# A change to a kernel

A Trainium2 kernel in raw Bass. Each change is traced through the code before it is run; then its result is given, and at the end why.

## The inputs

The reference program's inputs, by name, type and shape:

~~~text
x: float32 [8, 56, 128]
ctx_512: float32 [8, 1500, 64]
L0_attn_Wq: float32 [128, 128]
L0_attn_bq: float32 [128]
L0_attn_Wk: float32 [128, 128]
L0_attn_bk: float32 [128]
L0_attn_Wv: float32 [128, 128]
L0_attn_bv: float32 [128]
L0_attn_Wo: float32 [128, 128]
L0_attn_bo: float32 [128]
L0_xattn_ln1_g: float32 [128]
L0_xattn_ln1_b: float32 [128]
L0_xattn_ln2_g: float32 [128]
L0_xattn_ln2_b: float32 [128]
L0_xattn_a1_wq: float32 [16, 128, 32]
L0_xattn_a1_wk: float32 [16, 128, 32]
L0_xattn_a1_wv: float32 [16, 128, 32]
L0_xattn_a1_li1_w: float32 [512, 128]
L0_xattn_a1_li1_b: float32 [128]
L0_xattn_a1_lnx_g: float32 [128]
L0_xattn_a1_lnx_b: float32 [128]
L0_xattn_a1_lny_g: float32 [128]
L0_xattn_a1_lny_b: float32 [128]
L0_xattn_a1_ln3_g: float32 [128]
L0_xattn_a1_ln3_b: float32 [128]
L0_xattn_a1_li2_w: float32 [128, 512]
L0_xattn_a1_li2_b: float32 [512]
L0_xattn_a1_li3_w: float32 [512, 128]
L0_xattn_a1_li3_b: float32 [128]
L0_xattn_a2_wq: float32 [16, 128, 32]
L0_xattn_a2_wk: float32 [16, 64, 32]
L0_xattn_a2_wv: float32 [16, 64, 32]
L0_xattn_a2_li1_w: float32 [512, 128]
L0_xattn_a2_li1_b: float32 [128]
L0_xattn_a2_lnx_g: float32 [128]
L0_xattn_a2_lnx_b: float32 [128]
L0_xattn_a2_lny_g: float32 [64]
L0_xattn_a2_lny_b: float32 [64]
L0_xattn_a2_ln3_g: float32 [128]
L0_xattn_a2_ln3_b: float32 [128]
L0_xattn_a2_li2_w: float32 [128, 512]
L0_xattn_a2_li2_b: float32 [512]
L0_xattn_a2_li3_w: float32 [512, 128]
L0_xattn_a2_li3_b: float32 [128]
L0_ffn_weight: float32 [128, 128]
L0_ffn_bias: float32 [128]
L1_attn_conv_w: float32 [128, 4]
L1_attn_gate_w: float32 [128, 128]
L1_attn_gate_b: float32 [128]
L1_attn_mlp_up_w: float32 [512, 128]
L1_attn_mlp_up_b: float32 [512]
L1_attn_mlp_down_w: float32 [128, 512]
L1_attn_mlp_down_b: float32 [128]
L1_attn_state_in_w: float32 [512, 128]
L1_attn_state_out_w: float32 [128, 512]
L1_attn_state_decay_logit: float32 [4]
L1_attn_read_bits_w: float32 [18, 128]
L1_attn_write_bits_w: float32 [18, 128]
L1_attn_qkey_w: float32 [32, 128]
L1_attn_wkey_w: float32 [32, 128]
L1_attn_value_w: float32 [32, 128]
L1_attn_mem_out_w: float32 [128, 32]
L1_attn_write_gate_w: float32 [1, 128]
L1_attn_write_gate_b: float32 [1]
L1_attn_gate_long_w: float32 [1, 128]
L1_attn_gate_long_b: float32 [1]
L1_attn_gate_mem_w: float32 [1, 128]
L1_attn_gate_mem_b: float32 [1]
L1_xattn_Wq: float32 [128, 128]
L1_xattn_bq: float32 [128]
L1_xattn_Wk: float32 [64, 128]
L1_xattn_bk: float32 [128]
L1_xattn_Wv: float32 [64, 128]
L1_xattn_bv: float32 [128]
L1_xattn_Wo: float32 [128, 128]
L1_xattn_bo: float32 [128]
L1_ffn_gate_weight: float32 [8, 128]
L1_ffn_w_gate: float32 [8, 64, 128]
L1_ffn_w_up: float32 [8, 64, 128]
L1_ffn_w_down: float32 [8, 128, 64]
L1_ffn_ws_gate: float32 [128, 128]
L1_ffn_ws_up: float32 [128, 128]
L1_ffn_ws_down: float32 [128, 128]
~~~

## The kernel

This version passes the check below. Parts that the changes do not touch are left out, as marked.

~~~python
# ... lines 1 to 3 stand in the diff
F32 = mybir.dt.float32
BF16 = mybir.dt.bfloat16
I32 = mybir.dt.int32
ALU = mybir.AluOpType
ACT = mybir.ActivationFunctionType
X_AXIS = mybir.AxisListType.X
XY_AXES = mybir.AxisListType.XY
BATCH, SEQ, DM, CTX, CD = 8, 56, 128, 1500, 64
N = BATCH * SEQ
NP = N + 8
HEADS, TILES = 16, 4
PAIRS = BATCH // 2
CHUNKS, CP = 12, 125
ROWT = HEADS * SEQ // 128
TBLK, TB = 3, 500
HALF = N
# ... lines 20 to 24 left out
class Signal:
    def __init__(self, sem, products):
        self.sem, self.products, self.made = sem, products, 0
# ... lines 28 to 31 left out
    def count(self, product):
        return self.products.index(product) + 1
def build(nc, packs, where, ctx512, out):
    with ExitStack() as ctx:
# ... lines 36 to 41 left out
        params = {p: sb("w_" + p, list(a.shape)) for p, a in packs.items() if p != "fifth"}
        params["fifth"] = params["third"][:, 0:packs["fifth"].shape[1]]
        def par(name, lo=0, hi=None, rows=128):
            p, at, n = where[name]
            return params[p][0:rows, at + lo:at + (n if hi is None else hi)]
        def col(name, j=0, rows=128):
            return par(name, j, j + 1, rows)
        psum = ctx.enter_context(nc.psum_tensor("psum", [128, 8, 512], F32))
        def bank(b, n=512, rows=128):
            return psum[0:rows, b, 0:n]
        raw = sb("raw", [CP, BATCH * CHUNKS, CD])
        nrm = sb("nrm", [CP, BATCH * CHUNKS, CD])
        tokmem = sb("tok", [CP, 3, CHUNKS * 129 // 2])
# ... lines 55 to 72 left out
        qT = sb("qT", [128, TILES, NP])
# ... lines 74 to 76 left out
        qmem = qT[:, :, :].rearrange("p a b -> p (a b)")
        def spare(lo, shape, rows=128):
            n = shape[0] * (shape[1] if len(shape) > 1 else 1)
            v = qmem[0:rows, lo:lo + n]
# ... lines 81 to 83 left out
        class Region:
            def __init__(self):
                self.at = 0
            def take(self, shape, dt=F32, rows=128):
# ... lines 88 to 91 left out
                v = scratch[0:rows, self.at:self.at + words]
                self.at += words
                assert self.at <= SCRATCH, self.at
# ... lines 95 to 101 left out
        R = Region()
# ... lines 103 to 110 left out
        R = Region()
        CR = {}
        for i in range(2):
            CR["ya", i] = R.take([CTX], BF16)
            CR["yb", i] = R.take([CTX], BF16)
            CR["qa", i] = R.take([896], BF16)
            CR["qx", i] = R.take([896], BF16)
            CR["qb", i] = R.take([896], BF16)
        CR["p"] = R.take([RING, 896])
        CR["pl"] = R.take([RING, 896], BF16)
        usb = R.take([896])
        mxp = R.take([ROWT, TBLK])
        nmx = R.take([8], BF16)
        un = kT[:, 0, 0:ROWT * CD].rearrange("p (r d) -> p r d", d=CD)
        rec = R.take([8])
        def p_high(slot):
            return CR["p"][0:CP, slot, :].bitcast(BF16).rearrange("p (n two) -> p n two", two=2)[:, :, 1]
# ... lines 128 to 135 left out
        def y_ones_set(pool, done):
            for i in range(2):
                nc.gpsimd.memset(CR["yb", i][64:65, :], 1.0).then_inc(y_ones, 1)
# ... lines 139 to 143 left out
        def keep_warm(n, b=2, constant=None):
            constant = par("mean").bitcast(BF16) if constant is None else constant
            for _ in range(n):
                nc.tensor.matmul(bank(b, 256), constant[:, 0:128], constant, start=True, stop=True)
        def ln_pe(pe, k, x, ready, value):
# ... lines 149 to 153 left out
            if k:
                keep_warm(WARM)
            ln_mean(pe, k)
        def ln_mean(pe, k):
            pe.wait_ge(ln_sq, k + 1)
            nc.tensor.matmul(bank(1, N), par("mean"), sq[:, :], start=True, stop=True).then_inc(ln_var, 1)
            if k != 13:
                keep_warm(WARM2)
# ... lines 162 to 165 left out
        def ln_act(act, k, x=None, ready=None, value=0):
# ... lines 167 to 173 left out
            nc.scalar.activation(lv[:, :], bank(1, N), ACT.Ln,
                                 bias=col("eps", 0 if x is None else 1)).then_inc(ln_log, 1)
# ... lines 176 to 196 left out
        def attn0_pe(pe):
            pe.wait_ge(warm_set, 1)
            warm_up = sq[:, 0:128].bitcast(BF16)
            keep_warm(19, 0, warm_up)
            for name in "qk":
                if name == "q":
                    pe.wait_ge(loaded["first"], 16)
# ... lines 204 to 207 left out
            for p in range(PAIRS + 1):
                if p < PAIRS:
                    if p == 0:
                        pe.wait_ge(a0_dve.sem, a0_dve.count("k1"))
                    else:
                        keep_warm(16 if p == 1 else 0, 7, warm_up)
# ... lines 214 to 219 left out
                    if p == 0:
                        pe.wait_ge(a0_act.sem, a0_act.count("q3"))
                        pe.wait_ge(a0_dve.sem, a0_dve.count("k3"))
                        pe.wait_ge(pads_set, 1)
                    else:
                        keep_warm(WARM_A, 7)
                        pe.wait_ge(a0_dve.sem, a0_dve.count(f"s{p-1}"))
                    for h in range(HEADS):
                        j, r = h // 4, h % 4
                        for i in range(2):
                            b = 2 * p + i
                            mm = nc.tensor.matmul(psum[64 * i:64 * i + 64, 2 + r, 56 * j:56 * j + 56],
                                                  kT[32 * r:32 * r + 32, j, 56 * b:56 * b + 64],
                                                  qT[32 * r:32 * r + 32, j, 56 * b:56 * b + 56],
                                                  start=True, stop=True)
                    mm.then_inc(*a0_pe.done(f"s{p}"))
                if p:
                    g = p - 1
                    keep_warm(WARM_B, 7)
# ... lines 239 to 250 left out
            keep_warm(20, 7)
# ... lines 252 to 257 left out
        def attn0_act(act):
            for j in range(4):
                act.wait_ge(a0_pe.sem, a0_pe.count(f"q{j}"))
                nc.scalar.activation(qT[:, j, 0:N], bank(2 + j, N), ACT.Identity,
                                     bias=col("bq0", j)).then_inc(*a0_act.done(f"q{j}"))
            for p in pairs:
                act.wait_ge(a0_pe.sem, a0_pe.count(f"o{p}"))
                for i in range(2):
                    ins = nc.scalar.activation(
                        oT[:, :, 56 * (2 * p + i):56 * (2 * p + i) + 56],
                        bank(i, 224).rearrange("p (j t) -> p j t", t=56), ACT.Copy)
                ins.then_inc(*a0_act.done(f"o{p}"))
                context_square(act, p)
        def attn0_dve(dve):
# ... lines 272 to 276 left out
            for p in pairs:
# ... lines 278 to 280 left out
                for i in range(2):
                    ins = nc.vector.tensor_tensor(vS[64 * i:64 * i + 56, p, 0:512], psum[64 * i:64 * i + 56, 6, :],
                                                  par("bv0")[64 * i:64 * i + 56, :], ALU.add)
                ins.then_inc(*a0_dve.done(f"v{p}"))
# ... lines 285 to 298 left out
        def crows(g):
            return slice(24 * g, 24 * g + 24)
        def bc(ap, n):
            return ap.unsqueeze(len(ap.shape)).to_broadcast(list(ap.shape) + [n])
        def context_sum(dve, g):
            dve.wait_ge(raw_loaded[g], 32)
            nc.vector.tensor_reduce(csum[:, crows(g)], raw[:, crows(g), :], X_AXIS, ALU.add).then_inc(cx_sum, 1)
        def context_center(pool, g):
# ... lines 307 to 310 left out
            nc.gpsimd.tensor_tensor(nrm[:, crows(g), :], raw[:, crows(g), :], bc(csum[:, crows(g)], CD),
                                    ALU.subtract).then_inc(cx_cen, 1)
            pool.wait_ge(cx_cen, 2 * g + 2)
        def context_square(act, g):
# ... lines 315 to 317 left out
            nc.scalar.activation(csq[:, :, :], nrm[:, crows(g), :], ACT.Square).then_inc(cx_sq, 1)
# ... lines 319 to 321 left out
        def context_rstd(act):
            act.wait_ge(cx_var, 4)
            nc.scalar.activation(cvar[:, :], cvar[:, :], ACT.Ln, scale=1.0 / CD,
                                 bias=col("eps", 0, CP)).then_inc(cx_log, 1)
            act.wait_ge(cx_log, 1)
            nc.scalar.activation(crstd[:, :], cvar[:, :], ACT.Exp, scale=-0.5).then_inc(cx_rstd, 1)
        def context_scale(pool, step):
            g, k = step // 3, step % 3
            y = nrm[:, crows(g), :]
# ... lines 331 to 334 left out
            other = (bc(crstd[:, crows(g)], CD) if k == 0 else
                     par(("lnyg2", "lnyb2")[k - 1], rows=CP).unsqueeze(1).to_broadcast([CP, 24, CD]))
# ... lines 337 to 345 left out
        def self_pe(pe):
# ... lines 347 to 355 left out
            for p in pairs:
                pe.wait_ge(a1_act.sem, a1_act.count(f"q{p}"))
                for i in range(2):
                    b = 2 * p + i
                    for half in range(2):
                        mm = nc.tensor.matmul(psum[64 * half:64 * half + 64, 2 + p, 256 * i:256 * i + 256],
                                              yn[:, 56 * b:56 * b + 64], par("a1_wv", 256 * half, 256 * half + 256),
                                              start=True, stop=True)
                mm.then_inc(*a1_pe.done(f"v{p}"))
            def scores(p):
# ... lines 366 to 368 left out
                else:
                    keep_warm((0, 16, 24, 6)[p], 7)
                    pe.wait_ge(a1_dve.sem, a1_dve.count(f"sub{p-1}"))
                for h in range(HEADS):
                    j, r = h // 4, h % 4
                    for i in range(2):
                        b = 2 * p + i
                        mm = nc.tensor.matmul(psum[64 * i:64 * i + 64, 2 + r, 56 * j:56 * j + 56],
                                              qT[32 * r:32 * r + 32, j, 56 * b:56 * b + 64],
# ... lines 378 to 380 left out
            def turned(p):
                keep_warm((6, 30)[p == 3], 7)
# ... lines 383 to 385 left out
                for half in range(2):
                    for m in range(4 * half, 4 * half + 4):
                        mm = nc.tensor.transpose(psum[:, half, 128 * (m % 4):128 * (m % 4) + 128],
                                                 pr_[:, p % 2, 128 * m:128 * m + 128], par("ident"))
                    mm.then_inc(*a1_pe.done(f"t{p}{'ab'[half]}"))
            def outputs(p):
                keep_warm(WARM_D if p < PAIRS - 1 else 16, 7)
# ... lines 393 to 411 left out
        def value_half(half, p):
            v = vS[64 * half:64 * half + 64, p, :].rearrange("p (x s c) -> p x s c", x=16, s=2)
            return v[:, :, half, :], psum[64 * half:64 * half + 64, 2 + p, :].rearrange("p (x c) -> p x c", x=16)
        def self_act(act):
            for j in range(4):
                act.wait_ge(a1_pe.sem, a1_pe.count(f"q{j}"))
                nc.scalar.activation(qT[:, j, 0:N], bank(2 + j, N), ACT.Copy,
                                     scale=32.0 ** -0.5).then_inc(*a1_act.done(f"q{j}"))
            act.wait_ge(pads_set, 3)
            for p in pairs:
                act.wait_ge(a1_pe.sem, a1_pe.count(f"v{p}"))
                dst, src = value_half(0, p)
                nc.scalar.activation(dst, src, ACT.Copy).then_inc(*a1_act.done(f"v{p}"))
# ... lines 425 to 429 left out
            def output_copy(p):
                act.wait_ge(a1_pe.sem, a1_pe.count(f"o{p}"))
                nc.scalar.activation(oT[:, :, 112 * p:112 * p + 112],
                                     bank(6, 448).rearrange("p (j t) -> p j t", t=112),
                                     ACT.Copy).then_inc(*a1_act.done(f"o{p}"))
            exps(0)
            for p in pairs:
# ... lines 437 to 440 left out
                for half in range(2):
                    act.wait_ge(a1_pe.sem, a1_pe.count(f"t{p}{'ab'[half]}"))
                    ins = nc.scalar.activation(aT[:, 4 * half:4 * half + 4, :].rearrange("p a b -> p (a b)"),
                                               bank(half), ACT.Copy)
                ins.then_inc(*a1_act.done(f"t{p}"))
# ... lines 446 to 458 left out
        def self_dve(dve):
# ... lines 460 to 463 left out
            for p in pairs:
                dve.wait_ge(a1_pe.sem, a1_pe.count(f"v{p}"))
                dst, src = value_half(1, p)
                nc.vector.tensor_copy(dst, src).then_inc(*a1_dve.done(f"v{p}"))
            def scores_3d(p):
                return sc[:, p % 2, :].rearrange("p (r j t) -> p r j t", r=4, j=4)
            def subtract_max(p):
# ... lines 471 to 474 left out
                nc.vector.tensor_tensor(scores_3d(p), score_banks, bc(mx16.rearrange("p (r j) -> p r j", r=4), 56),
                                        ALU.subtract).then_inc(*a1_dve.done(f"sub{p}"))
# ... lines 477 to 494 left out
        class Mlp:
            def __init__(self, tag, k, proj=True):
                self.k = k
                self.pe = sig(tag + "_pe", ["proj"] * proj + [f"up{j}" for j in range(4)] + ["down"])
                self.act = sig(tag + "_act", [f"up{j}" for j in range(4)])
                self.dve = sig(tag + "_dve", ["xo", "hg", "h", "sum", "res"])
# ... lines 501 to 518 left out
            def run_act(self, act, bias, f, table):
                tables(table)
                for j in range(4):
                    act.wait_ge(self.pe.sem, self.pe.count(f"up{j}"))
                    nc.scalar.activation(hm[:, j, :], bank(2 + j, N), f,
                                         bias=col(bias, j)).then_inc(*self.act.done(f"up{j}"))
                tables(LN_EXP)
            def run_dve(self, dve, w, x, results):
# ... lines 527 to 529 left out
                dve.wait_ge(ln_rstd, self.k + 1)
                nc.vector.scalar_tensor_tensor(t2[:, 0:N], bank(0, N), col(w + "_ln3_g"), rstd[:, :], ALU.mult,
                                               ALU.mult).then_inc(*self.dve.done("hg"))
                dve.wait_ge(self.dve.sem, self.dve.count("hg"))
                nc.vector.tensor_scalar(xn[:, 0:N], t2[:, 0:N], col(w + "_ln3_b"), None,
                                        ALU.add).then_inc(*self.dve.done("h"))
                dve.wait_ge(self.dve.sem, self.dve.count("h"))
                nc.vector.tensor_tensor(t1[:, 0:N], xo[:, 0:N], x[:, 0:N], ALU.add).then_inc(*self.dve.done("sum"))
                dve.wait_ge(self.pe.sem, self.pe.count("down"))
                dve.wait_ge(self.dve.sem, self.dve.count("sum"))
                nc.vector.scalar_tensor_tensor(t1[:, 0:N], bank(6, N), col(w + "_li3_b"), t1[:, 0:N], ALU.add,
# ... lines 541 to 580 stand in the diff
            def freed(self, idx):
                return sum(u[0] not in "TN" for u, _ in self.order[:idx + 1])
            def wait_freed(self, eng, idx):
                u, b = self.order[idx]
                if u[0] == "T":
                    eng.wait_ge(self.y_set, 4 * b + 2 * u[1] + 2)
                elif u[0] == "N":
                    eng.wait_ge(self.mean_turned, 2 * b + u[1] + 1)
                else:
                    eng.wait_ge(self.aux_freed, self.freed(idx))
            def index(self, kind, k, b):
# ... lines 592 to 607 stand in the diff
                        mm = nc.tensor.transpose(yT_bank(B)[:, c, 0:CP], tok[b % 3][:, 6 * k + c, 0:128],
                                                 ident16[0:CP, 0:CP])
                elif kind == "M":
                    if k == 0:
                        pe.wait_ge(self.y_set, 4 * (b + 1))
                        pe.wait_ge(self.q_high, 2 * (b + 1))
# ... lines 614 to 621 stand in the diff
                    for r in range(4 * k, min(4 * k + 4, ROWT)):
                        mm = nc.tensor.matmul(psum[64:65, B, 128 * (r % 4):128 * (r % 4) + 128], nmx[:, r:r + 1],
                                              ident16[:, :], start=True, stop=True)
                elif kind == "N":
                    if k == 0:
                        pe.wait_ge(self.mean_set, b + 1)
                    for r in range(4 * k, min(4 * k + 4, ROWT)):
                        mm = nc.tensor.transpose(psum[0:64, B, 128 * (r % 4):128 * (r % 4) + 128], un[:, r, :],
                                                 par("ident"))
                else:
                    pe.wait_ge(self.mean_turned, 2 * b + 2)
# ... lines 633 to 639 stand in the diff
                on_pool = low_on_pool(n)
                count = sum(low_on_pool(m) == on_pool for m in range(n + 1))
                pe.wait_ge(self.low_pool if on_pool else self.low_dve, count)
# ... lines 643 to 653 stand in the diff
                        nc.tensor.matmul(psum[:, sums, 65 * r:65 * r + 65], rows, t[:, c, 64:129],
                                         start=(c == 0 and r == 0), stop=False, skip_group_check=True)
                        nc.tensor.matmul(psum[:, sums, 65 * r:65 * r + 64], rows, t[:, c, 0:64],
                                         start=False, stop=False, skip_group_check=True)
                else:
                    self.wait_low(pe, n)
                    for r in range(ROWT):
                        mm = nc.tensor.matmul(psum[:, sums, 65 * r:65 * r + 65],
                                              CR["pl"][0:CP, n % RING, 128 * r:128 * r + 128], t[:, c, 64:129],
                                              start=False, stop=(c == CHUNKS - 1), skip_group_check=True)
                    mm.then_inc(self.pv_done, 1)
            def tokens_pe(self, pe, ready):
                pe.wait_ge(*ready)
                for k, u in enumerate(FRONT[0:2]):
                    self.pe_unit(pe, u, k, 0)
# ... lines 669 to 679 stand in the diff
                        keep_warm(14)
                    if c == 0:
                        self.wait_freed(pe, self.index("A", 1, b))
                        pe.wait_ge(self.y_set, 4 * (b + 1))
                    S = 2 + 2 * (n % 2)
                    for lhs, rhs, rows in ((CR["ya", i], CR["qa", i], 128), (CR["yb", i], CR["qb", i], 65)):
                        for f in range(2):
                            mm = nc.tensor.matmul(bank(S + f, HALF, CP), lhs[0:rows, CP * c:CP * c + CP],
                                                  rhs[0:rows, HALF * f:HALF * f + HALF],
# ... lines 689 to 699 stand in the diff
                        self.pv(pe, n, half)
                for unit in self.last:
                    keep_warm(4, 2)
                    self.pe_unit(pe, *unit)
# ... lines 704 to 719 stand in the diff
                    for name, lo, hi in (("yb", 64, 128), ("ya", 0, 128)):
                        nc.scalar.activation(CR[name, i][0:hi - lo, cols].rearrange("p (c t) -> p c t", t=CP),
                                             yT_bank(B)[lo:hi, :, 0:CP], ACT.Copy).then_inc(self.y_set, 1)
                elif kind == "N":
                    act.wait_ge(self.aux_ready, idx + 1)
                    if k == 0 and b:
                        act.wait_ge(self.aux_ready, self.index("O", 0, b - 1) + 1)
                    lo, hi = (0, 512) if k == 0 else (512, 896)
                    nc.scalar.activation(usb[0:64, lo:hi], bank(B, hi - lo, 64), ACT.Copy).then_inc(self.mean_turned, 1)
            def tokens_act(self, act):
                for k, u in enumerate(FRONT[0:2]):
                    self.act_unit(act, u, k, 0)
            def run_act(self, act):
                for k, u in enumerate(FRONT[2:]):
                    self.act_unit(act, u, k + 2, 0)
                for n in range(CHUNKS * BATCH):
                    b, c = n // CHUNKS, n % CHUNKS
                    act.wait_ge(self.scores, n + 1)
                    if n >= RING:
                        act.wait_ge(self.pv_done, n - RING + 1)
# ... lines 740 to 746 stand in the diff
            def low_part(self, eng, ops, n, done):
                eng.wait_ge(self.probs, n + 1)
                if n >= RING:
                    eng.wait_ge(self.pv_done, n - RING + 1)
                ops.tensor_tensor(CR["pl"][0:CP, n % RING, :], CR["p"][0:CP, n % RING, :], p_high(n % RING),
# ... lines 752 to 758 stand in the diff
                    nc.vector.tensor_tensor(CR["qb", i][0:64, cols], bank(B, HALF, 64), CR["qa", i][0:64, cols],
                                            ALU.subtract).then_inc(self.aux_freed, 1)
                elif kind == "M":
                    dve.wait_ge(self.aux_ready, idx + 1)
                    r, t = k // TBLK, k % TBLK
                    nc.vector.tensor_reduce(mxp[:, r, t:t + 1], bank(B, TB), X_AXIS, ALU.max).then_inc(self.aux_freed, 1)
                    if k == 20:
                        dve.wait_ge(self.aux_freed, self.freed(idx))
                        nc.vector.tensor_reduce(nmx[:, 0:ROWT], mxp[:, :, :], X_AXIS, ALU.max,
                                                negate=True).then_inc(self.max_set, 1)
# ... lines 769 to 783 stand in the diff
                if b:
                    dve.wait_ge(self.aux_ready, self.index("N", 1, b - 1) + 1)
                nc.vector.tensor_tensor(un, sums[:, :, 0:64], bc(rec[:, 0:ROWT], 64), ALU.mult).then_inc(self.mean_set, 1)
            def run_dve(self, dve):
                for k, u in enumerate(FRONT):
# ... lines 789 to 795 stand in the diff
                        self.dve_unit(dve, *units.pop(0))
                    if not low_on_pool(n):
                        self.low_part(dve, nc.vector, n, self.low_dve)
                    for unit in units:
                        self.dve_unit(dve, *unit)
                self.mean(dve, BATCH - 1)
                for unit in self.last:
                    self.dve_unit(dve, *unit)
            def split_tokens(self, pool, b, k):
                i, lot = b % 3, slice(6 * k, 6 * k + 6)
                src = self.src[:, CHUNKS * b + 6 * k:CHUNKS * b + 6 * k + 6, :]
                nc.gpsimd.tensor_copy(tok[i][:, lot, 64:128], src).then_inc(self.tok_high, 1)
                pool.wait_ge(self.tok_high, 2 * b + k + 1)
                nc.gpsimd.tensor_tensor(tok[i][:, lot, 0:64], src, tok[i][:, lot, 64:128],
                                        ALU.subtract).then_inc(self.tok_set, 1)
            def run_pool(self, pool):
# ... lines 812 to 814 left out
                for n in range(CHUNKS * BATCH):
                    b, c = n // CHUNKS, n % CHUNKS
                    if low_on_pool(n):
                        self.low_part(pool, nc.gpsimd, n, self.low_pool)
                    if c in (1, 2) and b < BATCH - 2:
                        if b:
                            pool.wait_ge(self.pv_done, CHUNKS * b)
                        self.split_tokens(pool, b + 2, c - 1)
            def total_units(self):
                return self.freed(len(self.order) - 1)
        chain = sem("dve_chain")
        chained = [0]
        def link(dve, ins):
            chained[0] += 1
            ins.then_inc(chain, 1)
            dve.wait_ge(chain, chained[0])
        ln_b = sig("norms_b_dve", ["xb", "xn_g", "xn"])
        ln_c = sig("norms_c_dve", ["x2", "x3", "r3", "yr", "x4", "x5", "x6"])
        q2 = sig("q2_pe", [f"q{j}" for j in range(4)])
        q2_act = sig("q2_act", [f"q{j}" for j in range(4)])
# ... lines 835 to 842 stand in the diff
            pe.wait_ge(*ready)
            for j in range(4):
                nc.tensor.matmul(bank(2 + j, N), par(w, 128 * j, 128 * j + 128), x[:, 0:N],
                                 start=True, stop=True).then_inc(*s.done(f"q{j}"))
        def queries_act(act, scale, s, done, bias=None):
            for j in range(4):
                act.wait_ge(s.sem, s.count(f"q{j}"))
                nc.scalar.activation(qT[:, j, 0:N], bank(2 + j, N), ACT.Identity,
                                     bias=bqs[:, j:j + 1] if bias else 0.0, scale=scale).then_inc(*done.done(f"q{j}"))
        fp6_pe = sig("fp6_pe", ["wt", "xt", "xq", "out"])
        fp6_dve = sig("fp6_dve", ["w", "x", "sum"])
# ... lines 854 to 858 left out
        def quantize(dve, src, dst, rows, blocks):
            t, c, y = (f6[k].rearrange("p a b -> p (a b)")[0:rows, 0:32 * blocks].rearrange(
                "p (a b) -> p a b", b=32) for k in range(3))
            am, scl, inv = (am6[0:rows, k, 0:blocks] for k in range(3))
            link(dve, nc.vector.tensor_reduce(am, src, X_AXIS, ALU.max, apply_absolute_value=True))
            link(dve, nc.vector.tensor_scalar(scl, am, 1.0 / FP6_MAX, 1e-30, ALU.mult, ALU.max))
            link(dve, nc.vector.reciprocal(inv, scl))
            link(dve, nc.vector.tensor_tensor(t, src, bc(inv, 32), ALU.mult))
# ... lines 867 to 870 left out
            link(dve, nc.vector.tensor_tensor(t, y, t, ALU.subtract))
# ... lines 872 to 881 left out
        def fp6_weights_act(act):
            act.wait_ge(fp6_pe.sem, fp6_pe.count("wt"))
            nc.scalar.activation(wT6[:, :], bank(7, 128), ACT.Copy).then_inc(*fp6_act.done("wt"))
        def fp6_pe_run(pe):
# ... lines 886 to 890 left out
            keep_warm(WARM_F, 5)
# ... lines 892 to 898 left out
        def fp6_act_run(act):
            act.wait_ge(fp6_pe.sem, fp6_pe.count("xq"))
            nc.scalar.activation(t2[:, 0:N], bank(3, N), ACT.Copy).then_inc(*fp6_act.done("xq"))
# ... lines 902 to 916 left out
        R = Region()
        xp = R.take([BATCH, SEQ + 3])
# ... lines 919 to 944 left out
        R = Region()
# ... lines 946 to 950 left out
        def mem_pool_early(pool):
            pool.wait_ge(loaded["fifth"], 16)
            nc.gpsimd.tensor_scalar(bqs[:, :], par("x_bq"), 8.0 ** -0.5, None, ALU.mult).then_inc(bq_scaled, 1)
            pool.wait_ge(cross1.aux_freed, cross1.total_units())
# ... lines 955 to 959 left out
        def mem_pe_run(pe):
# ... lines 961 to 966 left out
            keep_warm(20, 5)
# ... lines 968 to 975 left out
            for b, n in ((5, "a"), (6, "b"), (7, "c")):
                nc.tensor.matmul(bank(b, N, 64), par("form_" + n, rows=64), wb[0:64], start=True, stop=True
                                 ).then_inc(*m_pe.done("f" + n))
            pe.wait_ge(m_dve.sem, m_dve.count("rbits"))
            nc.tensor.matmul(bank(2, N, 64), par("form_r", rows=64), rb[0:64], start=True, stop=True
# ... lines 981 to 985 left out
            for b, l, r in ((3, fa, fb), (5, fc, fr)):
                for h in range(2):
                    for g in range(4):
                        rows, cols = slice(32 * h, 32 * h + 8), slice(112 * g, 112 * g + 112)
                        mm = nc.tensor.matmul(psum[0:112, b + h, cols], l[rows, cols], r[rows, cols],
# ... lines 991 to 996 left out
            keep_warm(15, 7)
# ... lines 998 to 1006 left out
            keep_warm(12, 3)
# ... lines 1008 to 1012 left out
            keep_warm(12, 5)
# ... lines 1014 to 1024 left out
            keep_warm(8, 2)
# ... lines 1026 to 1031 left out
            nc.tensor.matmul(bank(1, N), par("mem_out", rows=32), readT[0:32, 0:N], start=True, stop=True
                             ).then_inc(*m_pe.done("mem"))
        def mem_act_run(act):
            act.wait_ge(m_pe.sem, m_pe.count("gate"))
            nc.scalar.activation(gs, bank(2, N), ACT.Sigmoid, bias=col("gate_b")).then_inc(*m_act.done("gs"))
            act.wait_ge(m_dve.sem, m_dve.count("h"))
            nc.scalar.activation(hs, h_, ACT.Sigmoid).then_inc(*m_act.done("hs"))
            for b, n, f in ((5, "a", fa), (6, "b", fb), (7, "c", fc)):
                act.wait_ge(m_pe.sem, m_pe.count("f" + n))
                nc.scalar.activation(f[0:64], bank(b, N, 64), ACT.Copy).then_inc(*m_act.done("f" + n))
            act.wait_ge(m_pe.sem, m_pe.count("tok"))
            nc.scalar.activation(tk[0:112], psum[0:112, 4, 0:388].rearrange("p (g c) -> p g c", c=97),
                                 ACT.Copy).then_inc(*m_act.done("tok"))
            nc.scalar.activation(wg[0:112], psum[0:112, 4, 96:388:97], ACT.Sigmoid,
                                 bias=col("write_gate_b", 0, 112)).then_inc(*m_act.done("write"))
            act.wait_ge(m_pe.sem, m_pe.count("long_gate"))
            nc.scalar.activation(glong, bank(0, N), ACT.Sigmoid, bias=col("gate_long_b")
                                 ).then_inc(*m_act.done("long_gate"))
            act.wait_ge(m_pe.sem, m_pe.count("mem_gate"))
            nc.scalar.activation(gmem, bank(1, N), ACT.Sigmoid, bias=col("gate_mem_b")
# ... lines 1052 to 1054 left out
            nc.scalar.activation(zc[0:112], tk[0:112, :, 96], ACT.Identity, bias=col("write_gate_b", 0, 112)
# ... lines 1056 to 1061 left out
            nc.scalar.activation(lz[0:112], ez[0:112], ACT.Ln, bias=col("eps", 2, 112)).then_inc(*m_act.done("lz"))
# ... lines 1063 to 1070 left out
            nc.scalar.activation(readT[0:32, 0:N], bank(7, N, 32), ACT.Copy).then_inc(*m_act.done("turn"))
        def mem_pool_run(pool):
# ... lines 1073 to 1077 left out
            pool.wait_ge(m_dve.sem, m_dve.count("par"))
            pool.wait_ge(m_dve.sem, m_dve.count("ell"))
            pool.wait_ge(m_dve.sem, m_dve.count("count"))
# ... lines 1081 to 1091 left out
            for part in range(2):
                for a in range(2):
                    out_ = kv[0:112, :, 64 * part + 32 * a:64 * part + 32 * a + 32].rearrange(
                        "p (h g) c -> p h g c", h=2)
                    src = t3[:, :, 32 + 32 * part:64 + 32 * part].unsqueeze(1).to_broadcast([112, 2, 4, 32])
                    ins = nc.gpsimd.tensor_tensor(
                        out_, src, bc(par2[0:112, :, a].rearrange("p (h g) -> p h g", h=2), 32), ALU.mult)
            ins.then_inc(*m_pool.done("kv"))
        def mem_dve_run(dve):
# ... lines 1101 to 1109 left out
            for j in range(1, 4):
                ins = nc.vector.scalar_tensor_tensor(hv, xp[:, :, j:j + SEQ], col("conv_w", j), hv, ALU.mult, ALU.add)
                if j < 3:
                    link(dve, ins)
            ins.then_inc(*m_dve.done("h"))
# ... lines 1115 to 1128 left out
            nc.vector.scalar_tensor_tensor(ell[0:112], rz_[0:112], -1.0, lz[0:112], ALU.mult, ALU.subtract
                                           ).then_inc(*m_dve.done("ell"))
            dve.wait_ge(m_pe.sem, m_pe.count("same"))
            def wide(name):
                return par(name, rows=112).unsqueeze(1).to_broadcast([112, 2, 448])
# ... lines 1134 to 1140 left out
            nc.vector.tensor_reduce(cnt[0:112], el[0:112], X_AXIS, ALU.add).then_inc(*m_dve.done("count"))
            dve.wait_ge(m_dve.sem, m_dve.count("count"))
# ... lines 1143 to 1156 left out
            for h, b in ((0, 7), (1, 2)):
                ins = nc.vector.tensor_tensor(s_same(h), psum[0:112, b, 0:448].rearrange("p (g t) -> p g t", g=4),
                                              bc(par2[0:112, 4 * h:4 * h + 4, 1], 112), ALU.is_equal)
            link(dve, ins)
            dve.wait_ge(m_pool.sem, m_pool.count("diag"))
            for h in range(2):
                ins = nc.vector.tensor_tensor(el[0:112, 4 * h:4 * h + 4, :], el[0:112, 4 * h:4 * h + 4, :], s_same(h),
                                              ALU.mult)
            ins.then_inc(*m_dve.done("same"))
# ... lines 1166 to 1171 left out
            for h in range(2):
                k_ = psum[0:112, 5 + h, :].rearrange("p (g c) -> p g c", c=128)[:, :, 0:64].rearrange(
                    "p g (a d) -> p g a d", a=2)
                ins = nc.vector.tensor_tensor(
                    s1[0:112, 4 * h:4 * h + 4, :].rearrange("p g (a d) -> p g a d", a=2), k_,
                    tk[0:112, :, 0:32].unsqueeze(2).to_broadcast([112, 4, 2, 32]), ALU.mult)
            link(dve, ins)
            for h in range(2):
                ins = nc.vector.tensor_reduce(sc16[0:112, :, 2 * h:2 * h + 2],
                                              s1[0:112, 4 * h:4 * h + 4, :].rearrange("p g (a d) -> p g a d", a=2),
                                              X_AXIS, ALU.add)
            link(dve, ins)
            link(dve, nc.vector.tensor_reduce(m4[0:112], sc16[0:112], X_AXIS, ALU.max))
            link(dve, nc.vector.tensor_tensor(sc16[0:112], sc16[0:112], bc(m4[0:112], 4), ALU.subtract))
# ... lines 1186 to 1192 left out
            for h in range(2):
                v_ = psum[0:112, 5 + h, :].rearrange("p (g c) -> p g c", c=128)[:, :, 64:128].rearrange(
                    "p g (a d) -> p g a d", a=2)
                ins = nc.vector.tensor_tensor(s1[0:112, 4 * h:4 * h + 4, :].rearrange("p g (a d) -> p g a d", a=2), v_,
                                              bc(sc16[0:112, :, 2 * h:2 * h + 2], 32), ALU.mult)
            link(dve, ins)
# ... lines 1199 to 1257 left out
        def moe_act(act):
# ... lines 1259 to 1265 left out
            for j in range(4):
                if j == 2:
                    act.wait_ge(e_pe.sem, e_pe.count("turn"))
                    nc.scalar.activation(combT, bank(1, N, 8), ACT.Copy).then_inc(*e_act.done("turn"))
# ... lines 1270 to 1272 left out
        def moe_dve(dve):
# ... lines 1274 to 1279 left out
            link(dve, nc.vector.tensor_tensor(ge[:, :, :], ge[:, :, :],
                                              par("lower_index", rows=112).unsqueeze(1).to_broadcast([112, 4, 64]),
# ... lines 1282 to 1310 left out
        def _(sp):
            for p in ("first", "second", "third", "fourth"):
                sp.dma_start(params[p][:, :], packs[p]).then_inc(loaded[p], 16)
                if p == "second":
                    for b in range(BATCH):
                        sp.dma_start(raw[:, CHUNKS * b:CHUNKS * b + CHUNKS, :],
                                     ctx512[b].rearrange("(p c) d -> p c d", c=CHUNKS)).then_inc(raw_loaded[b // 2], 16)
# ... lines 1318 to 1323 left out
        def _(pool):
            for t in (qT, kT):
# ... lines 1326 to 1338 left out
            cross1.run_pool(pool)
# ... lines 1340 to 1343 left out
            cross2.run_pool(pool)
        @block.scalar
        def _(act):
# ... lines 1347 to 1358 left out
            cross1.tokens_act(act)
            queries_act(act, 32.0 ** -0.5, q2, q2_act)
            fp6_weights_act(act)
            cross1.run_act(act)
# ... lines 1363 to 1373 left out
            cross2.tokens_act(act)
            act.wait_ge(bq_scaled, 1)
            queries_act(act, 8.0 ** -0.5, q3, q3_act, bias=True)
            cross2.run_act(act)
            act.wait_ge(loaded["fifth"], 16)
            act.wait_ge(cross2.aux_freed, cross2.total_units())
            for j in range(2):
                nc.scalar.activation(oT[:, j, :], oT[:, j, :], ACT.Identity, bias=col("x_bv", j)
# ... lines 1382 to 1393 left out
        def _(dve):
# ... lines 1395 to 1417 left out
            cross1.run_dve(dve)
# ... lines 1419 to 1433 left out
            cross2.run_dve(dve)
            dve.wait_ge(loaded["fifth"], 16)
            dve.wait_ge(cross2.aux_freed, cross2.total_units())
# ... lines 1437 to 1446 left out
        def _(pe):
# ... lines 1448 to 1455 left out
            cross1.tokens_pe(pe, (ln_b.sem, ln_b.count("xn_g")))
# ... lines 1457 to 1459 left out
            cross1.run_pe(pe, q2_act)
            mlp2.run_pe(pe, "a2", cross1.aux_freed, cross1.total_units())
# ... lines 1462 to 1469 left out
            cross2.tokens_pe(pe, (ln_c.sem, ln_c.count("x4")))
            queries_pe(pe, "x_wq", x2, (ln_c.sem, ln_c.count("x4")), q3)
            cross2.run_pe(pe, q3_act)
            keep_warm(WARM_H, 2)
# ... lines 1474 to 1482 left out
def _pad_heads(w):
    import numpy as np
# ... lines 1485 to 1493 left out
def _key_weights(wk, bk):
    import numpy as np
    out = np.zeros((128, 16, 65), wk.dtype)
    for h in range(16):
        r = 32 * (h % 4)
        out[r:r + 32, h, :64] = wk[h].T
        out[r:r + 32, h, 64] = bk[h]
    return out.reshape(128, 16 * 65)
def _constants():
    import numpy as np
# ... lines 1504 to 1551 left out
def _packs(i):
    import numpy as np
# ... lines 1554 to 1556 left out
    def rows(v, n=128):
# ... lines 1558 to 1565 left out
    first = {
# ... lines 1567 to 1572 left out
    second = {
        "bv0": rows(_pad_heads(i[P1 + "bv"].reshape(1, 128))),
# ... lines 1575 to 1577 left out
        "lnyg2": rows(i["L0_xattn_a2_lny_g"]), "lnyb2": rows(i["L0_xattn_a2_lny_b"]),
    }
    X = "L0_xattn_"
# ... lines 1581 to 1590 left out
    wv = i[X + "a1_wv"].transpose(1, 0, 2)
# ... lines 1592 to 1621 left out
    wk = np.zeros((16, 64, 32), f)
# ... lines 1623 to 1638 left out
    for p, pack in (("first", first), ("second", second), ("third", third), ("fourth", fourth), ("fifth", fifth)):
        at, cols = 0, []
# ... lines 1641 to 1665 left out
~~~

## The check

Each version is built for the chip and then run in the instruction-level simulator with its race detector on. The run must end, and the outputs must be finite and agree with the reference within bounds. A version can fail by a data race, a semaphore race, a deadlock, NaN or inf, wrong values, a read of memory that it has not written, or a refusal by the build. The simulator fills memory that was never written with NaN and refuses most reads of bytes that still belong to an earlier tile. The race detector takes semaphore waits and drains, with what follows from them, as order. Queue order serves between TensorE's matmuls and transposes, except in the row-tile case below; on another engine it does not order a compute instruction's write after an earlier compute instruction's read, whatever the distance. It also counts as data races, when nothing orders them, two engines on one PSUM bank and 32-partition quadrant, reads included; two matmuls from different row tiles of one tiling mode into one bank and quadrant; and two Pool instructions in which different Q7 cores both read or both write the same 16 partitions, the cores being counted from each operand's start partition. A wait on an engine's compute instruction covers its earlier compute instructions. Most reads of SBUF or PSUM bytes last written under another tensor's name are refused, padding included.

## Change 1, to the kernel above

~~~diff
--- before.py
+++ after.py
@@ -1,3 +1,4 @@
+import itertools
 from contextlib import ExitStack
 import concourse.bass as bass
 from concourse import mybir
@@ -541,40 +542,47 @@
                                                ALU.add).then_inc(*self.dve.done("res"))
         FRONT = [("T", 0), ("T", 1), ("Q", 0), ("Q", 1)] + [("M", u) for u in range(21)] + [("A", 0), ("A", 1)]
         LAG = 2
+        M_LOTS = [(2, 2), (3, 2), (4, 2), (5, 2), (6, 2), (6, 2), (7, 2), (8, 2), (8, 2), (9, 2), (10, 1)]
+        SIDE = (0, 1, 7)
         def low_on_pool(n):
-            return n % 2 == 0 if n >= CHUNKS * (BATCH - 1) + 3 else n % CHUNKS >= 3
+            return n % 2 == 0 if n >= CHUNKS * (BATCH - 1) + 3 else n % CHUNKS not in (0, 1, 11)
         def placement(front, outputs):
             at = [[] for _ in range(CHUNKS)]
             if front:
-                for c in range(4):
-                    at[c] += FRONT[c:c + 1]
-                for c in range(4, 11):
-                    at[c] += FRONT[3 * c - 8:3 * c - 5]
-                at[11] += FRONT[25:27]
+                at[0] += [[FRONT[0]], [FRONT[1]]]
+                at[1] += [FRONT[2:4]]
+                first = 4
+                for c, size in M_LOTS:
+                    at[c] += [FRONT[first:first + size]]
+                    first += size
+                at[11] += [[FRONT[25]], [FRONT[26]]]
             if outputs:
-                at[3] += [("N", 0), ("N", 1)]
-                at[5] += [("O", 0)]
+                at[3] += [[("N", 0), ("N", 1)]]
+                at[5] += [[("O", 0)]]
             return at
+        def slot_of(h):
+            return 8 * (h % 4 // 2) + 2 * (h // 4) + h % 2
         class Cross:
-            def __init__(self, tag, src, wk, wv):
-                self.tag, self.src, self.wk, self.wv = tag, src, wk, wv
+            def __init__(self, tag, src, wk, wv, biased):
+                self.tag, self.src, self.wk, self.wv, self.biased = tag, src, wk, wv, biased
                 (self.aux_ready, self.aux_freed, self.scores, self.probs, self.pv_done, self.mean_turned, self.tok_high,
-                 self.tok_set, self.y_set, self.q_high, self.max_set, self.rec_set, self.mean_set, self.low_dve,
+                 self.tok_set, self.y_set, self.q_high, self.max_set, self.top_set, self.rec_set, self.mean_set, self.low_dve,
                  self.low_pool) = (
                     sem(f"{tag}_{n}") for n in (
                         "aux_ready", "aux_freed", "scores", "probs", "pv", "mean_turned", "tok_high", "tok_set",
-                        "y_set", "q_high", "max_set", "rec_set", "mean_set", "low_dve", "low_pool"))
+                        "y_set", "q_high", "max_set", "top_set", "rec_set", "mean_set", "low_dve", "low_pool"))
                 self.order = [(u, 0) for u in FRONT]
                 self.steps = []
                 for b in range(BATCH):
-                    lots = []
-                    for lot in placement(b < BATCH - 1, b > 0):
-                        lots.append([])
-                        for u in lot:
-                            owner = b - 1 if u[0] in "NO" else b + 1
-                            lots[-1].append((u, len(self.order), owner))
-                            self.order.append((u, owner))
-                    self.steps.append(lots)
+                    self.steps.append([])
+                    for lots in placement(b < BATCH - 1, b > 0):
+                        self.steps[-1].append([])
+                        for lot in lots:
+                            self.steps[-1][-1].append([])
+                            for u in lot:
+                                owner = b - 1 if u[0] in "NO" else b + 1
+                                self.steps[-1][-1][-1].append((u, len(self.order), owner))
+                                self.order.append((u, owner))
                 self.last = [(u, len(self.order) + k, BATCH - 1)
                              for k, u in enumerate([("N", 0), ("N", 1), ("O", 0)])]
                 self.order += [(u, b) for u, _, b in self.last]
@@ -592,16 +600,30 @@
                 return self.order.index(((kind, k), b))
             def pe_unit(self, pe, u, idx, b):
                 kind, k = u
-                if kind == "M" and b == 0:
-                    keep_warm(2 if k else 12, 6)
-                if idx >= 2:
-                    self.wait_freed(pe, idx - 2)
-                B, i = idx % 2, b % 2
+                paired = kind == "Q" or kind == "M" and k < 20
+                first_of_two = paired and k % 2 == 0
+                if kind == "M" and b == 0 and (first_of_two or k == 20):
+                    keep_warm(4 if k else 12, 6)
+                if first_of_two or not paired:
+                    if idx >= 3:
+                        self.wait_freed(pe, idx - 3)
+                    if first_of_two and idx >= 2:
+                        self.wait_freed(pe, idx - 2)
+                B, i = SIDE[idx % 3], b % 2
                 if kind == "Q":
-                    for h in range(8 * k, 8 * k + 8):
-                        mm = nc.tensor.matmul(psum[0:65, B, 56 * (h % 8):56 * (h % 8) + 56],
-                                              par(self.wk, 65 * h, 65 * h + 65),
-                                              qT[:, h // 4, 56 * b:56 * b + 56], start=True, stop=True)
+                    if k:
+                        return
+                    for n in range(8):
+                        for half in range(2):
+                            j, r = n // 2, 2 * half + n % 2
+                            rows = slice(64 * half, 64 * half + 64)
+                            h = 4 * j + r
+                            mm = nc.tensor.matmul(psum[0:65, SIDE[(idx + half) % 3], 56 * n:56 * n + 56],
+                                                  par(self.wk, 65 * h, 65 * h + 65)[rows, :],
+                                                  qT[rows, j, 56 * b:56 * b + 56], start=True, stop=True)
+                            if n == 7:
+                                mm.then_inc(self.aux_ready, 1)
+                    return
                 elif kind == "T":
                     pe.wait_ge(self.tok_set, 2 * b + k + 1)
                     for c in range(6):
@@ -614,8 +636,9 @@
                         if b < 2:
                             pe.wait_ge(y_ones, 2 if self is cross1 else 4)
                     r, t = k // TBLK, k % TBLK
-                    mm = nc.tensor.matmul(bank(B, TB), CR["qx", i][0:65, 128 * r:128 * r + 128],
-                                          CR["yb", i][0:65, TB * t:TB * t + TB], start=True, stop=True)
+                    rows = slice(64 * (k % 2), 64 * (k % 2) + 64)
+                    mm = nc.tensor.matmul(bank(B, TB), CR["qa", i][rows, 128 * r:128 * r + 128],
+                                          CR[("yb", "ya")[k % 2], i][rows, TB * t:TB * t + TB], start=True, stop=True)
                 elif kind == "A":
                     if k == 0:
                         pe.wait_ge(self.max_set, b + 1)
@@ -633,7 +656,8 @@
                     for h in range(HEADS):
                         j, r = h // 4, h % 4
                         mm = nc.tensor.matmul(psum[32 * r:32 * r + 32, B, 56 * j:56 * j + 56],
-                                              par(self.wv, 32 * h, 32 * h + 32, 64), usb[0:64, 56 * h:56 * h + 56],
+                                              par(self.wv, 32 * h, 32 * h + 32, 64),
+                                              usb[0:64, 56 * slot_of(h):56 * slot_of(h) + 56],
                                               start=True, stop=True)
                 mm.then_inc(self.aux_ready, 1)
             def wait_low(self, pe, n):
@@ -643,11 +667,11 @@
             def pv(self, pe, n, half):
                 b, c = n // CHUNKS, n % CHUNKS
                 t = tok[b % 3]
-                sums = 6 + b % 2
+                sums = 6
                 if half == 0:
                     pe.wait_ge(self.probs, n + 1)
-                    if c == 0 and b >= 2:
-                        pe.wait_ge(self.mean_set, b - 1)
+                    if c == 0 and b:
+                        pe.wait_ge(self.mean_set, b)
                     high = p_high(n % RING)
                     for r in range(ROWT):
                         rows = high[:, 128 * r:128 * r + 128]
@@ -669,11 +693,11 @@
             def run_pe(self, pe, start):
                 for k, u in enumerate(FRONT[2:]):
                     if u[0] == "Q":
-                        pe.wait_ge(start.sem, start.count(f"q{2 * u[1] + 1}"))
+                        pe.wait_ge(start.sem, start.count("q3"))
                     self.pe_unit(pe, u, k + 2, 0)
                 for n in range(CHUNKS * BATCH):
                     b, c, i = n // CHUNKS, n % CHUNKS, n // CHUNKS % 2
-                    units = list(self.steps[b][c])
+                    lots = list(self.steps[b][c])
                     if n >= 2:
                         pe.wait_ge(self.probs, n - 1)
                     if n == 0:
@@ -689,11 +713,12 @@
                                                   start=(rows == 128), stop=(rows == 65), skip_group_check=True)
                     mm.then_inc(self.scores, 1)
                     for half in range(2):
-                        if units:
-                            self.pe_unit(pe, *units.pop(0))
+                        if lots:
+                            for unit in lots.pop(0):
+                                self.pe_unit(pe, *unit)
                         if n >= LAG:
                             self.pv(pe, n - LAG, half)
-                    for unit in units:
+                    for unit in itertools.chain(*lots):
                         self.pe_unit(pe, *unit)
                 for n in range(CHUNKS * BATCH - LAG, CHUNKS * BATCH):
                     for half in range(2):
@@ -704,16 +729,17 @@
                 keep_warm(WARM_G, 2)
             def act_unit(self, act, u, idx, b):
                 kind, k = u
-                B, i = idx % 2, b % 2
+                B, i = SIDE[idx % 3], b % 2
                 if kind == "Q":
                     act.wait_ge(self.aux_ready, idx + 1)
                     if k == 0 and b >= 2:
                         act.wait_ge(self.aux_freed, self.freed(self.index("A", 1, b - 2)))
                     cols = slice(HALF * k, HALF * k + HALF)
                     nc.scalar.activation(CR["qa", i][0:64, cols], bank(B, HALF, 64), ACT.Copy)
-                    nc.scalar.activation(CR["qa", i][64:128, cols], bank(B, HALF, 64), ACT.Copy)
-                    nc.scalar.activation(CR["qx", i][0:65, cols], bank(B, HALF, 65),
-                                         ACT.Copy).then_inc(self.q_high, 1)
+                    ins = nc.scalar.activation(CR["qa", i][64:128, cols], bank(B, HALF, 64), ACT.Copy)
+                    if self.biased:
+                        ins = nc.scalar.activation(CR["qx", i][64:65, cols], psum[64:65, B, 0:HALF], ACT.Copy)
+                    ins.then_inc(self.q_high, 1)
                 elif kind == "T":
                     act.wait_ge(self.aux_ready, idx + 1)
                     cols = slice(6 * CP * k, 6 * CP * (k + 1))
@@ -740,7 +766,7 @@
                     S = 2 + 2 * (n % 2)
                     nc.scalar.activation(CR["p"][0:CP, n % RING, :].rearrange("p (f n) -> p f n", f=2),
                                          psum[0:CP, S:S + 2, 0:HALF], ACT.Exp).then_inc(self.probs, 1)
-                    for unit in self.steps[b][c]:
+                    for unit in itertools.chain(*self.steps[b][c]):
                         self.act_unit(act, *unit)
                 for unit in self.last:
                     self.act_unit(act, *unit)
@@ -752,7 +778,7 @@
                                   ALU.subtract).then_inc(done, 1)
             def dve_unit(self, dve, u, idx, b):
                 kind, k = u
-                B, i = idx % 2, b % 2
+                B, i = SIDE[idx % 3], b % 2
                 if kind == "Q":
                     dve.wait_ge(self.q_high, 2 * b + k + 1)
                     cols = slice(HALF * k, HALF * k + HALF)
@@ -769,15 +795,21 @@
                 elif kind == "A":
                     dve.wait_ge(self.aux_ready, idx + 1)
                     lo, hi = (0, 512) if k == 0 else (512, 896)
-                    nc.vector.tensor_tensor(CR["qb", i][64:65, lo:hi], psum[64:65, B, 0:hi - lo], CR["qx", i][64:65, lo:hi],
-                                            ALU.add).then_inc(self.aux_freed, 1)
+                    shift, below = CR["qb", i][64:65, lo:hi], psum[64:65, B, 0:hi - lo]
+                    if self.biased:
+                        bias = CR["qx", i][64:65, lo:hi]
+                        nc.vector.tensor_tensor(shift, below, bias, ALU.subtract).then_inc(self.top_set, 1)
+                        dve.wait_ge(self.top_set, 2 * b + k + 1)
+                        nc.vector.tensor_tensor(shift, shift, bias, ALU.add).then_inc(self.aux_freed, 1)
+                    else:
+                        nc.vector.tensor_copy(shift, below).then_inc(self.aux_freed, 1)
                 elif kind == "O":
                     dve.wait_ge(self.aux_ready, idx + 1)
                     nc.vector.tensor_copy(oT[:, :, 56 * b:56 * b + 56],
                                           psum[:, B, 0:224].rearrange("p (j t) -> p j t", t=56)
                                           ).then_inc(self.aux_freed, 1)
             def mean(self, dve, b):
-                sums = psum[:, 6 + b % 2, 0:65 * ROWT].rearrange("p (r d) -> p r d", d=65)
+                sums = psum[:, 6, 0:65 * ROWT].rearrange("p (r d) -> p r d", d=65)
                 dve.wait_ge(self.pv_done, CHUNKS * (b + 1))
                 nc.vector.reciprocal(rec[:, 0:ROWT], sums[:, :, 64]).then_inc(self.rec_set, 1)
                 dve.wait_ge(self.rec_set, b + 1)
@@ -789,7 +821,7 @@
                     self.dve_unit(dve, u, k, 0)
                 for n in range(CHUNKS * BATCH):
                     b, c = n // CHUNKS, n % CHUNKS
-                    units = list(self.steps[b][c])
+                    units = list(itertools.chain(*self.steps[b][c]))
                     if c == LAG and b:
                         self.mean(dve, b - 1)
                     if units:
@@ -835,8 +867,8 @@
         q3 = sig("q3_pe", [f"q{j}" for j in range(4)])
         q3_act = sig("q3_act", [f"q{j}" for j in range(4)] + ["v0", "v1"])
         mlp1, mlp2, mlp3 = Mlp("mlp1", 3), Mlp("mlp2", 6), Mlp("mlp3", 10, False)
-        cross1 = Cross("cross1", nrm, "a2_wk", "a2_wv")
-        cross2 = Cross("cross2", raw, "x_wk", "x_wv")
+        cross1 = Cross("cross1", nrm, "a2_wk", "a2_wv", False)
+        cross2 = Cross("cross2", raw, "x_wk", "x_wv", True)
         def queries_pe(pe, w, x, ready, s):
             if w == "x_wq":
                 pe.wait_ge(loaded["fifth"], 16)
~~~

### Trace

1. The hunks, in order.
- `itertools` is imported.
- `M_LOTS` and `SIDE = (0, 1, 7)` are new. `low_on_pool` now sends chunks 0, 1 and 11 to DVE, and `placement` nests units in lots.
- `slot_of` is new. `Cross` gains `biased` and the semaphore `top_set`, and `order`/`steps` are rebuilt.
- `pe_unit` works with three side banks, paired Q and M units on 64-row tiles, and waits on idx-3 and idx-2.
- M reads `qa` and `yb`/`ya` instead of `qx`/`yb`. O reads `usb` through `slot_of`.
- `pv` and `mean` use bank 6 only, and `pv` waits on `mean_set` b.
- `run_pe` waits on q3 and walks lots.
- `act_unit` and `dve_unit` take banks from `SIDE`. `qx` is written only at row 64, and only when biased.
- DVE's A subtracts and re-adds the bias, or copies.
- The constructors pass `False` and `True`.

2. Do the lots cover FRONT? The sizes in `M_LOTS` are ten 2s and one 1, giving 21, so `first` runs from 4 to 25. FRONT[25] and FRONT[26] go to chunk 11. The most lots in a chunk is two, so both halves on PE take one lot each. PE pops lots in order, and ACT and DVE use `itertools.chain(*...)`, which is the order in which `self.order` was filled. The indices agree.

3. Can the paired units put two row tiles in one bank? For Q at idx 2, half 0 writes `SIDE[2]` = 7 and half 1 writes `SIDE[3 % 3]` = 0, interleaved. They are different banks, so the row-tile rule of the Trainium skill's PSUM page (different row tiles may not access one bank at the same time) is kept within the pair. M at idx 4 and 5 uses banks 1 and 7; idx 6 and 7 use 0 and 1. M at idx 7 reuses bank 1 of idx 4 with the other row tile. The first of that pair, idx 6, waits `wait_freed(pe, idx - 3)` for 3 and `idx - 2` for 4. That DVE release follows the earlier matmul. This closes for every pair. An unpaired unit waits idx-3, its own bank's previous user. M 20, A, T, N and O are covered inside the unit sequence.

4. Do the Q increments match? The `return` skips the last `mm.then_inc`, but `if n == 7: mm.then_inc(self.aux_ready, 1)` fires for half 0 and then half 1. That makes two, and the k=1 call returns at once. ACT's `aux_ready, idx + 1` waits are met in order, since matmuls complete in program order by the Trainium skill's TensorE page.

5. Is the head layout kept? For head h = 4j + r, the half is r // 2 and the column is 2j + r % 2. `slot_of` gives 8 * (h % 4 // 2) + 2 * (h // 4) + h % 2, the same place in 896 columns. Rows 64*half hold r in {0,1} or {2,3}, and `_key_weights` is zero off its 32 rows, so K = 64 loses nothing. The O read agrees with it.

6. Does M still compute a proper shift? `ya` rows 64:128 and `yb` rows 0:64 both receive `yT_bank(B)[64:128]`, and `qa` has the same 64 rows twice. The bias row is gone from the maximum, but it is constant over keys, so softmax does not change. Biased: `shift` = below - bias, then + bias, ordered by `top_set` at 2b+k+1. Row 64 of `qx` is written by ACT from PSUM row 64 before `q_high`, on which DVE's Q waited. Unbiased: `qx` is neither written nor read. No unwritten read appears.

7. Can one sums bank deadlock or race? At n = 12b+2, PE issues scores and two M units, then `pv` of chunk 12b waits `mean_set` b. DVE runs `mean(b-1)` at c = 2 before its M units, after `pv_done` 12b. That count needs pv of chunk 12b-1, issued at step 12b+1, and its low part, which c = 11 gives to DVE earlier in its queue. The M units at c = 2 wait for T1 and Q0 (idx-3, idx-2); Q0 was released at c = 1. No cycle shows. PE overwrites bank 6 only after the `un` read that increments `mean_set`. RING is left out, so its margin is not counted.

8. Do Q and T units moved earlier overwrite live data? At n = 12b ACT has waited `scores` n+1 before T of b+1 writes `ya`/`yb` of the other parity. All scores of b-1 are complete by then. Q at 12b+1 has the same cover, plus the A wait for b-1.

9. Who used bank 7 before the first side unit takes it? Previously bank 7 was first used by `pv` of b = 1. Now the first Q, idx 2, writes it. The printed ACT order is `cross1.tokens_act(act)`, `queries_act(act, ..., q2, q2_act)`, `fp6_weights_act(act)`, `cross1.run_act(act)`. The third contains `nc.scalar.activation(wT6[:, :], bank(7, 128), ACT.Copy)`, a read of bank 7 over all 128 partitions.

PE's waits before Q of idx 2 are `start.count("q3")` on `q2_act`, then `wait_freed(pe, 0)`, which is `y_set` >= 2. There is no idx-3 wait, as idx is 2. Both increments come from ACT instructions ahead of the `wT6` copy, so neither covers it. `aux_ready` orders ACT after PE, not PE after the copy.

10. Could the copy be held earlier by something else? It waits `fp6_pe` "wt", a PE product issued before `run_pe`; that orders PE's write before ACT's read only. On PE, lines 1457 to 1459 are left out; a wait there on `fp6_act` "wt" would close it. The former code had no visible need for one so early, because its next write to bank 7 came behind many later ACT increments. On the printed lines, the Q matmuls write partitions 0 to 64 of bank 7, columns 0 to 447, while ACT may be reading columns 0 to 127. That is the same bank and quadrants, and overlapping bytes too.

11. Remaining places, briefly. `keep_warm` on bank 6 runs only for b = 0 M units, before `pv` begins. For cross2, what last touched bank 7 stands partly in omitted lines, behind the `ln_c` wait. `yT_bank` is left out, so its indexing with 7 is not judged. The new tensor operands start at partitions 0 or 64, which is within the row-tile positions.

12. Weighing. The pairing, layout, shift and sums bank close. The remaining fault is step 9: bank 7 joins the side banks while `fp6_weights_act` still reads it, and the visible waits stop one ACT instruction short. The forecast is a data race on PSUM bank 7 between the first Q matmuls of cross1 and the ACT copy to `wT6`. The doubt is a hidden wait in lines 1457 to 1459.

Verdict before the run: it fails with a data race (chance of passing: 22 in 100).

### Result

The version passed the check. It also gave the right result on a Trainium2 chip.

## Why change 1 passed

A near version failed with a data race:

~~~text
RaceCondition: Single-core race (core 0)
READ(qT) without proper synchronization with prior op WRITE(qT) which is Activation instruction #297, but this READ is only synchronized with Activation instructions through #296.
Prior Instruction I-1368 : ACT Activation wait:S[q3_pe]>=3 out=[dt.float32@qT_set+912:[[1824, 128], [1, 448]]] in=[dt.float32@psum_set+2048:[[4096, 128], [1, 448]], dt.float32@bqs_set+2:[[4, 128], [1, 1]], 0.3535533905932738, 0] func=ActivationFunctionType.Identity  update:S[q3_act]++1
[cut]
~~~

From that version to this one:

~~~diff
--- before.py
+++ after.py
@@ -694,5 +694,5 @@
                 for k, u in enumerate(FRONT[2:]):
                     if u[0] == "Q":
-                        pe.wait_ge(start.sem, start.count(f"q{2 * u[1] + 1}"))
+                        pe.wait_ge(start.sem, start.count("q3"))
                     self.pe_unit(pe, u, k + 2, 0)
                 for n in range(CHUNKS * BATCH):
~~~

The easiest place to break is the first Q pair. Its loop now runs `j, r = n // 2, 2 * half + n % 2` over n = 0 to 7, and `qT[rows, j, ...]` reads all four j in the k = 0 call; the k = 1 call returns at once. All four query tiles must therefore be written before that call, and `pe.wait_ge(start.sem, start.count("q3"))` waits for the last of them.

The near version waited `start.count(f"q{2 * u[1] + 1}")`, which is q1 for u[1] = 0. Its message names the write: `qT_set+912` is 2 * 456, so j = 2, `S[q3_pe]>=3` is product q2, and `bqs_set+2` agrees. The read was synchronized through #296, likely the j = 1 activation, while #297 is j = 2. The reading instruction is cut; it is likely the n = 4 matmul of cross2's first Q pair.

The deciding rule is in the code and the message: a semaphore count covers only the activations up to it. The pair's two row tiles also stay in different banks through `SIDE[(idx + half) % 3]`, as the PSUM page requires.

The trace in hindsight. Step 12 went wrong: it took step 9's list of PE's waits, which holds only the printed ones, as complete, and turned "the visible waits stop one ACT instruction short" into a race although step 10 had noted that a wait in the omitted part would close it. The run shows no such race, so some ordering covers the `wT6` copy; which one is not printed.

No step tested the wait that mattered. Step 1 only listed "`run_pe` waits on q3", step 9 used it for bank 7, and step 5 checked the head layout without asking when `qT` tiles j = 2 and 3 are written. The new loop's `j = n // 2` beside `start.count("q3")` would have shown both the need and the cover.

The checks of lots, banks, increments and the single sums bank in steps 2 to 8 agree with the code on recount.

To carry over. When a reordering makes one unit read every tile that two units used to read in parts, check that its wait counts the last producer of the whole set. An ordering that only omitted lines could supply is a doubt, not a finding.
